# A change to a kernel

A Trainium2 kernel in Tile. Each change is traced through the code before it is run; then its result is given, and at the end why.

## The inputs

From the reference program:

~~~python
kernel_name = 'mk_cond_seq_d1_seqx_r4_1f72d1'
~~~

The reference program's inputs, by name, type and shape:

~~~text
x: float32 [16, 256, 288]
cond_1152: float32 [16, 288]
L0_cond_w_mod: float32 [288, 1728]
L0_cond_b_mod: float32 [1728]
L0_cond_w_qkv: float32 [288, 864]
L0_cond_b_qkv: float32 [864]
L0_cond_g_q: float32 [18]
L0_cond_g_k: float32 [18]
L0_cond_w_proj: float32 [288, 288]
L0_cond_b_proj: float32 [288]
L0_cond_w1: float32 [288, 1152]
L0_cond_b1: float32 [1152]
L0_cond_w2: float32 [1152, 288]
L0_cond_b2: float32 [288]
~~~

## The kernel

This version passes the check below. Parts that the changes do not touch are left out, as marked.

~~~python
from contextlib import ExitStack
import concourse.bass as bass
import concourse.tile as tile
from concourse import mybir
from concourse.masks import make_identity
from concourse._compat import with_exitstack
F32 = mybir.dt.float32
F32R = mybir.dt.float32r
F16 = mybir.dt.float16
I32 = mybir.dt.int32
AF = mybir.ActivationFunctionType
ALU = mybir.AluOpType
AX = mybir.AxisListType
PSUM = bass.MemoryType.PSUM
DRAM = bass.MemoryType.DRAM
P = 128
B, N, H = 16, 256, 288
HX = H + 64
HZ = 3 * P
NH, HD = 16, 18
MLP = 1152
NF = MLP // P
EPS = 1e-6
QKS = 4096.0
LOGIT_CAP = 40.0
class Block:
    def __init__(self, tc, args):
        self.tc, self.nc = tc, tc.nc
        (self.x, self.cT, self.w_mod, self.b_mod, self.w_qkv, self.b_qkv, self.g_q, self.g_k,
         self.w_proj, self.b_proj, self.w1, self.b1, self.w2, self.b2, self.out) = args
    def constants(self, ctx):
        tc, nc = self.tc, self.nc
        cp = ctx.enter_context(tc.tile_pool(name="const", bufs=1))
        self.ident = cp.tile([P, P], F32, name="ident")
        make_identity(nc, self.ident)
        self.ident16 = cp.tile([P, P], F16, name="ident16")
        nc.vector.tensor_copy(self.ident16, self.ident)
        self.eps = cp.tile([P, 1], F32, name="eps")
        nc.gpsimd.memset(self.eps, EPS)
        self.selrow = cp.tile([P, B, 32], F32, name="selrow")
        nc.gpsimd.memset(self.selrow, 1.0)
        nc.gpsimd.affine_select(out=self.selrow, in_=self.selrow, pattern=[[1, B], [0, 2], [-1, B]],
                                compare_op=ALU.is_equal, fill=0.0, base=0, channel_multiplier=0)
        self.lomask = cp.tile([P, 1], F32, name="lomask")
        nc.gpsimd.memset(self.lomask, 0.0)
        nc.gpsimd.memset(self.lomask[32:64, :], -1.0)
        nc.vector.tensor_reduce(self.lomask[96:128, :], self.ident[96:128, 112:128], AX.X, ALU.add,
                                negate=True)
        self.scf = [cp.tile([P, 3, B], F32, name=f"scf{i}") for i in range(2)]
        for t in self.scf:
            nc.gpsimd.memset(t, 1.0)
# ... lines 52 to 57 stand in the diff
        self.wp = (wp.tile([P, 2, H], F32R, name="wph"), wp.tile([P, 2, H], F32R, name="wpl"),
                   wp.tile([P, H], F32R, name="wpr"))
        self.w1s = (wp.tile([P, 2, MLP], F32R, name="w1h"), wp.tile([P, 2, MLP], F32R, name="w1l"),
                    wp.tile([P, MLP], F32R, name="w1r"))
# ... lines 62 to 73 stand in the diff
        nc.vector.tensor_scalar(mx, mx, 1e-30, None, ALU.max)
        rm = sp.tile([P, 1], F32, name="grec")
        nc.vector.reciprocal(rm, mx)
        nc.vector.tensor_scalar(self.ggn, gq, rm, None, ALU.mult)
        nc.vector.tensor_scalar(self.lscale, mx, HD ** -0.5 / (QKS * QKS), None, ALU.mult)
# ... lines 79 to 126 stand in the diff
            nc.vector.tensor_scalar(s, s, 1.0, None, ALU.add)
            nc.vector.reciprocal(s, s)
            nc.vector.tensor_tensor(s, s, c, ALU.mult)
    def mod_rows(self, s, wm):
        nc, p = self.nc, self.pools
# ... lines 132 to 139 stand in the diff
        return mod
    def mod_features(self, s, wm):
        nc, p = self.nc, self.pools
        mod = self.mod_rows(s, wm)
        nc.vector.tensor_copy(mod[:, H:HX].rearrange("p (r d) -> p r d", d=32),
                              mod[:, 256:H].unsqueeze(1).to_broadcast([B, 2, 32]))
        tp = p["w"].tile([P, 512], F32, name="pst", tag="w")
        tpv = tp[:, 0:48].rearrange("p (c b) -> p c b", b=B)
        for c in range(3):
            rows = 96 if c == 2 else P
            nc.tensor.transpose(tpv[0:rows, c, :], mod[:, c * P:c * P + rows], self.ident[0:B, 0:B])
        if s in (1, 4):
            scf = self.scf[s // 3]
            nc.vector.tensor_copy(scf[:, 0:2, :], tpv[:, 0:2, :])
            nc.vector.tensor_copy(scf[0:96, 2, :], tpv[0:96, 2, :])
            return None
        dup = p["tmp"].tile([P, 3, 2, B], F32, name="shl", tag="tmp")
        nc.gpsimd.memset(dup[:, 2, :, :], 0.0)
        nc.gpsimd.memset(dup[96:97, 2, :, :], 1.0)
        for c, rows in ((0, P), (1, P), (2, 32)):
# ... lines 160 to 220 stand in the diff
                               reason="activation tables")
    def table(self, name):
        ins = self.nc.scalar.preload_act_table_set(name)
        for a in self.tabled:
            self.order(ins, a)
        self.tabled, self.loaded = [], ins
    def act(self, *a, **k):
        ins = self.nc.scalar.activation(*a, **k)
        self.order(ins, self.loaded)
        self.tabled.append(ins)
    def rstd(self, var, n, inv, gain, tag):
        nc, pool = self.nc, self.pools["tiny"]
        v, h, y, t = (pool.tile([P, n], F32, name=f"{k}_{tag}", tag=f"{k}_{tag}") for k in "vhyt")
        nc.vector.tensor_scalar(v, var, inv, EPS, ALU.mult, ALU.add)
        nc.vector.tensor_scalar(y.bitcast(I32), v.bitcast(I32), -0.5, float(0x5F3759DF), ALU.mult, ALU.add)
        nc.vector.tensor_scalar(h, v, -0.5, None, ALU.mult)
        for k in range(3):
            nc.vector.tensor_tensor(t, y, y, ALU.mult)
            nc.vector.tensor_tensor(t, t, h, ALU.mult)
            nc.vector.scalar_tensor_tensor(y, t, 1.5, y, ALU.add, ALU.mult)
        if gain != 1.0:
            nc.vector.tensor_scalar(y, y, gain, None, ALU.mult)
        return y
    def stats(self, src, mv, t, tag):
        nc = self.nc
        st = self.pools["tiny"].tile([P, 6], F32, name="st_" + tag, tag="st_" + tag)
        nc.vector.bn_stats(st, src[:, t, 0:H])
        nc.vector.bn_aggr(mv[:, t, :], st)
    def norm(self, src, mv, b, tag):
        nc, p = self.nc, self.pools
        r = self.rstd(mv[:, :, 1], 2, 1.0, 1.0, tag)
        w = src.shape[2]
        z = p["z"].tile([P, 2, HZ], F32, name="z", tag="z_" + tag)
        nc.gpsimd.tensor_copy(z[:, :, HX:HZ], self.selrow[:, b:b + 1, :].to_broadcast([P, 2, 32]))
        for t in range(2):
            nc.vector.tensor_scalar(z[:, t, 0:w], src[:, t, :], mv[:, t, 0:1], r[:, t:t + 1],
                                    ALU.subtract, ALU.mult)
        if w == H:
# ... lines 259 to 283 stand in the diff
        wh, wl, wr = w
        return ([(xh[:, c, :], wh[:, c, :]) for c in range(2)] + [(xh[:, c, :], wl[:, c, :]) for c in range(2)]
                + [(xl[:, c, :], wh[:, c, :]) for c in range(2)] + [(xh[:, 2, :], wr)])
    def load(self, b):
        nc, p = self.nc, self.pools
        x = p["x"].tile([P, 2, HX], F32, name="x", tag="x")
        xv = self.x[b].rearrange("(t p) h -> p t h", p=P)
        nc.sync.dma_start(out=x[:, :, 0:H], in_=xv)
        for c in range(H, HX, 32):
            nc.sync.dma_start(out=x[:, :, c:c + 32], in_=xv[:, :, 256:H])
        self.xs[b] = x
    def load_gates(self, b):
        ga = self.pools["ga"].tile([P, H], F32, name="ga", tag="ga")
        self.nc.sync.dma_start(out=ga, in_=self.rows[b, 0, :].partition_broadcast(P))
        gl = self.pools["gl"].tile([P, 2, H], F32, name="gl", tag="gl")
        self.nc.sync.dma_start(out=gl, in_=self.rows[b, 1:3, :].partition_broadcast(P))
        self.gs[b] = ga, gl
    def stage_a0(self, b):
        x = self.xs[b]
        mv = self.pools["tiny"].tile([P, 2, 2], F32, name="mv_n1", tag="mv_n1")
        for t in range(2):
# ... lines 305 to 378 stand in the diff
            mx = p["tiny"].tile([P, NH], F32, name="mx", tag="mx")
            for j in range(8):
                s = p["s"].tile([P, 2, 2, N], F32, name="s", tag="s")
                for h in range(2):
                    nc.tensor.matmul(s[:, h, 0, :], lhsT=qt[64 * h:64 * h + 54, j, t * P:t * P + P],
# ... lines 384 to 391 stand in the diff
        va = self.va[b % 2]
        rows = 56 if self.exact_max else 54
        ot = p["ot"].tile([P, 4, N], F32, name="ot", tag="ot")
        es = {}
        def scores(j):
            s = p["s"].tile([P, 2, 2, N], F32, name="s", tag="s")
            for m in range(2):
                for h in range(2):
                    nc.tensor.matmul(s[:, h, m, :], lhsT=kt[64 * h:64 * h + rows, j, m * P:m * P + P],
                                     rhs=qt[64 * h:64 * h + rows, j, :], start=True, stop=True)
            e = p["e"].tile([P, 2, 2, N], F32, name="e", tag="e")
            with self.tc.high_priority(offset=400):
                self.act(e, s, AF.Exp, scale=self.lscale)
            es[j] = e
        scores(0)
        yield
        scores(1)
        yield
        for g in range(4):
            for j in (2 * g + 2, 2 * g + 3):
                if j < 8:
                    scores(j)
                    yield
            po = p["w"].tile([P, 512], F32, name="po", tag="w")
            for m in range(2):
                for i in range(4):
                    nc.tensor.matmul(po[32 * i:32 * i + 32, 0:N], lhsT=va[:, m, 4 * g + i, :],
                                     rhs=es[2 * g + i // 2][:, i % 2, m, :], start=(m == 0), stop=(m == 1),
                                     tile_position=(0, 32 * i), skip_group_check=True)
                if m == 1:
                    nc.vector.tensor_copy(ot[:, g, :], po[:, 0:N])
                yield
        self.ots[b] = ot
    def stage_c1(self, b):
        nc, p = self.nc, self.pools
        ot = self.ots.pop(b)
        for t in range(2):
            pt = p["w"].tile([P, NH, 32], F32, name="pto", tag="w")
# ... lines 430 to 432 left out
            rs = p["tiny"].tile([P, NH], F32, name="rs", tag="rs")
# ... lines 434 to 440 left out
    def stage_c2(self, b):
        nc, p = self.nc, self.pools
        self.ots[b] = []
        for t in range(2):
            pt = p["w"].tile([P, 512], F32, name="pto2", tag="w")
            for c in range(3):
                nc.tensor.transpose(pt[:, c * P:c * P + P], self.os[t][:, c * P:c * P + P], self.ident)
            ptv = pt[:, 0:3 * P].rearrange("p (c d) -> p c d", d=P)
            hi = p["o"].tile([P, 3, P], F32R, name="oh", tag="oh")
            lo = p["o"].tile([P, 2, P], F32R, name="ol", tag="ol")
            nc.scalar.activation(hi, ptv, AF.Copy)
            nc.vector.tensor_tensor(lo, ptv[:, 0:2, :], hi[:, 0:2, :].bitcast(F32), ALU.subtract)
            nc.vector.tensor_tensor(hi[64:96, 2, :], ptv[64:96, 2, :], hi[64:96, 2, :].bitcast(F32), ALU.subtract)
            self.ots[b].append((hi, lo))
            yield
    def stage_c3(self, b):
        nc, p = self.nc, self.pools
        x, (ga, gl) = self.xs.pop(b), self.gs[b]
        x1 = p["x1"].tile([P, 2, H], F32, name="x1", tag="x1")
        mv = p["tiny"].tile([P, 2, 2], F32, name="mv_n2", tag="mv_n2")
        for t in range(2):
            pp = p["w"].tile([P, 512], F32, name="pproj", tag="w")
            tm = self.terms(self.ots[b][t], self.wp)
            for i, (xx, ww) in enumerate(tm):
                nc.tensor.matmul(pp[:, 0:H], lhsT=xx, rhs=ww, start=(i == 0), stop=(i == len(tm) - 1))
            tmp = p["tmp"].tile([P, H], F32, name="tmp", tag="tmp")
            nc.vector.tensor_tensor(tmp, pp[:, 0:H], ga, ALU.mult)
            nc.vector.tensor_tensor(x1[:, t, :], tmp, x[:, t, 0:H], ALU.add)
            self.stats(x1, mv, t, "n2")
            yield
        del self.ots[b]
        self.z2s[b] = self.norm(x1, mv, b, "n2")
        for t in range(2):
# ... lines 474 to 481 stand in the diff
        hh = p["h"].tile([P, NF, N], F32R, name="hh", tag="hh")
        hl = p["h"].tile([P, NF, N], F32R, name="hl", tag="hl")
        tm = self.terms(xt, self.w1s)
        for f0 in range(0, NF, 2):
            n = min(2, NF - f0)
            pf = p["w"].tile([P, 2, N], F32, name="pf", tag="w")
            for f in range(n):
                c0 = (f0 + f) * P
                for i, (xx, ww) in enumerate(tm):
                    nc.tensor.matmul(pf[:, f, :], lhsT=ww[:, c0:c0 + P], rhs=xx, start=(i == 0),
                                     stop=(i == len(tm) - 1))
                if f < n - 1:
                    yield
            hr = p["hr"].tile([P, 2, N], F32, name="hr", tag="hr")
            with self.tc.high_priority(offset=400):
                self.act(hr[:, 0:n, :], pf[:, 0:n, :], AF.Gelu_apprx_tanh)
                self.act(hh[:, f0:f0 + n, :], pf[:, 0:n, :], AF.Gelu_apprx_tanh)
            nc.gpsimd.tensor_tensor(hl[:, f0:f0 + n, :], hr[:, 0:n, :], hh[:, f0:f0 + n, :].bitcast(F32), ALU.subtract)
            yield
        self.hs[b] = (hh, hl)
    def stage_e(self, b, t):
        nc, p = self.nc, self.pools
        hh, hl = self.hs[b]
        wh, wl = self.w2s
        x1, gl = self.x1s[b], self.gs[b][1]
        py = p["w"].tile([P, 512], F32, name="py", tag="w")
        k = 0
        for (hx, wx) in ((hh, wh), (hh, wl), (hl, wh)):
            for f in range(NF):
                nc.tensor.matmul(py[:, 0:H], lhsT=hx[:, f, t * P:t * P + P], rhs=wx[:, f, :],
                                 start=(k == 0), stop=(k == 3 * NF - 1))
                k += 1
                if k % 3 == 0 and k < 3 * NF:
                    yield
        tmp = p["tmp"].tile([P, H], F32, name="tmp", tag="tmp")
        nc.vector.tensor_tensor(tmp, py[:, 0:H], gl[:, 0, :], ALU.mult)
        yo = p["yo"].tile([P, H], F32, name="yo", tag="yo")
        nc.gpsimd.tensor_tensor(yo, tmp, x1[:, t, :], ALU.add)
        nc.sync.dma_start(out=self.out[b, t * P:t * P + P, :], in_=yo)
# ... lines 521 to 526 stand in the diff
        pre = "m" if exact_max else "f"
# ... lines 528 to 557 stand in the diff
        for g in gens:
            for _ in g:
                pass
    @staticmethod
    def mix(script, **gens):
# ... lines 563 to 604 stand in the diff
            yield from g
@with_exitstack
def dit_block_kernel(ctx: ExitStack, tc: tile.TileContext, *args):
# ... lines 608 to 615 stand in the diff
        k.blocks(False)
    with cmp.Else():
        k.blocks(True)
_INS = ["x", "cond_1152", "L0_cond_w_mod", "L0_cond_b_mod", "L0_cond_w_qkv", "L0_cond_b_qkv", "L0_cond_g_q",
        "L0_cond_g_k", "L0_cond_w_proj", "L0_cond_b_proj", "L0_cond_w1", "L0_cond_b1", "L0_cond_w2", "L0_cond_b2"]
_OUTS = [((B, N, H), "float32")]
def kernel(**inputs):
    import numpy as _np
# ... lines 624 to 629 left out
    for name in _INS:
# ... lines 631 to 633 left out
        args.append(nc.dram_tensor(f"in_{name}_dram", a.shape, _mybir.dt.from_np(a.dtype), kind="ExternalInput").ap())
    for i, (shape, dtype) in enumerate(_OUTS):
        dt = _mybir.dt.from_np(_np.dtype(dtype))
        args.append(nc.dram_tensor(f"out_{i}_dram", shape, dt, kind="ExternalOutput").ap())
# ... lines 638 to 641 left out
~~~

## The check

Each version is built for the chip and then run in the instruction-level simulator with its race detector on. The run must end, and the outputs must be finite and agree with the reference within bounds. A version can fail by a data race, a semaphore race, a deadlock, NaN or inf, wrong values, a read of memory that it has not written, or a refusal by the build. The simulator fills memory that was never written with NaN and refuses most reads of bytes that still belong to an earlier tile. Tile gives a tile its slot at its first write; tiles of one tag take their slots in the order in which the code first writes them, while other ready work may be reordered; a deadlock over slots is found when the kernel is built.

## Change 1, to the kernel above

~~~diff
--- before.py
+++ after.py
@@ -52,6 +52,16 @@
         self.ggn = cp.tile([P, HD], F32, name="ggn")
         self.lscale = cp.tile([P, 1], F32, name="lscale")
         self.flag = cp.tile([1, 1], I32, name="flag")
+        self.va = [cp.tile([P, 2, NH, 32], F32, name=f"va{i}") for i in range(2)]
+        self.stacks = cp.tile([P, 2, 2, NH, 64], F16, name="stacks")
+        self.os = [cp.tile([P, HZ], F32, name=f"o{i}") for i in range(2)]
+        for v in self.va:
+            nc.gpsimd.memset(v, 1.0)
+        nc.gpsimd.memset(self.stacks[:, :, 0, :, :], 0.0)
+        nc.gpsimd.memset(self.stacks[:, :, 1, :, :], 8192.0)
+        for o in self.os:
+            nc.gpsimd.tensor_copy(o[:, HX:HZ], self.selrow[:, 0, :])
+        self.sg = cp.tile([P, 3, B], F32, name="sg")
         wp = ctx.enter_context(tc.tile_pool(name="weights", bufs=1))
         self.wq = (wp.tile([P, 2, 3 * H], F32R, name="wqh"), wp.tile([P, 2, 3 * H], F32R, name="wql"),
                    wp.tile([P, 3 * H], F32R, name="wqr"))
@@ -62,12 +72,14 @@
         self.w2s = (wp.tile([P, NF, H], F32R, name="w2h"), wp.tile([P, NF, H], F32R, name="w2l"))
         dp = ctx.enter_context(tc.tile_pool(name="scratch", bufs=1, space=DRAM))
         self.rows = dp.tile([B, 3, H], F32, name="rows")
+    def load_gains(self, pool):
+        nc = self.nc
+        self.gq = pool.tile([P, HD], F32, name="gq")
+        self.gk = pool.tile([P, HD], F32, name="gk")
+        nc.sync.dma_start(out=self.gq, in_=self.g_q.partition_broadcast(P))
+        nc.sync.dma_start(out=self.gk, in_=self.g_k.partition_broadcast(P))
     def gains(self, sp):
-        nc = self.nc
-        gq = sp.tile([P, HD], F32, name="gq")
-        gk = sp.tile([P, HD], F32, name="gk")
-        nc.sync.dma_start(out=gq, in_=self.g_q.partition_broadcast(P))
-        nc.sync.dma_start(out=gk, in_=self.g_k.partition_broadcast(P))
+        nc, gq, gk = self.nc, self.gq, self.gk
         nc.vector.tensor_tensor(gq, gq, gk, ALU.mult)
         mx = sp.tile([P, 1], F32, name="gmax")
         nc.vector.tensor_reduce(mx, gq, AX.X, ALU.max, apply_absolute_value=True)
@@ -79,48 +91,51 @@
         fl = sp.tile([1, 1], F32, name="fl")
         nc.vector.tensor_scalar(fl, mx[0:1, :], LOGIT_CAP / HD ** 0.5, None, ALU.is_le)
         nc.vector.tensor_copy(self.flag, fl)
-    def stage(self, cols, tag="e"):
-        return self.pools[tag].tile([P, cols], F32, name="stage", tag=tag)
-    def load_weight(self, w, bias, c0, c1, tags=("e", "e", "e")):
+    def load_weight(self, w, bias, st, rows=1):
         nc = self.nc
-        st = [self.stage(c1 - c0, t) for t in tags]
         for c in range(2):
-            nc.sync.dma_start(out=st[c], in_=w[c * P:c * P + P, c0:c1])
+            nc.sync.dma_start(out=st[c], in_=w[c * P:c * P + P, :])
         for k in range(3):
-            nc.sync.dma_start(out=st[2][32 * k:32 * k + 32, :], in_=w[256:288, c0:c1])
-        nc.sync.dma_start(out=st[2][96:97, :], in_=bias[c0:c1].unsqueeze(0))
-        return st
+            nc.sync.dma_start(out=st[2][32 * k:32 * k + 32, :], in_=w[256:288, :])
+        nc.sync.dma_start(out=st[2][96:96 + rows, :], in_=bias.partition_broadcast(rows))
     def split(self, hi, lo, src):
         self.nc.scalar.activation(hi, src, AF.Copy)
         self.nc.gpsimd.tensor_tensor(lo, src, hi.bitcast(F32), ALU.subtract)
-    def finish_rest(self, st, dst, lhs, cols, step):
-        nc, p = self.nc, self.pools
-        for c0 in range(0, cols, step):
-            pt = p["w"].tile([P, 512], F32, name="pst", tag="w")
-            for i, (l, c) in enumerate(lhs):
-                nc.tensor.matmul(pt[96:128, :step], lhsT=l, rhs=st[c][0:l.shape[0], c0:c0 + step],
-                                 start=(i == 0), stop=(i == len(lhs) - 1))
-            nc.vector.tensor_copy(st[2][96:128, c0:c0 + step], pt[96:128, :step])
-        nc.scalar.activation(dst, st[2], AF.Copy)
-        for r0, r1 in ((32, 64), (96, 128)):
-            nc.vector.scalar_tensor_tensor(dst[r0:r1, :], dst[r0:r1, :].bitcast(F32), self.lomask[r0:r1, :],
-                                           st[2][r0:r1, :], ALU.mult, ALU.add)
-    def load_mod(self, s, tag="e"):
+    def bias_rows(self, st, lhs, cols, step):
+        nc, p = self.nc, self.pools
+        for c0 in range(0, cols, 2 * step):
+            n = min(2, (cols - c0) // step)
+            pt = p["s"].tile([P, 2, 512], F32, name="pbias", tag="s")
+            for h in range(n):
+                a = c0 + h * step
+                for i, (l, c) in enumerate(lhs):
+                    nc.tensor.matmul(pt[96:128, h, 0:step], lhsT=l, rhs=st[c][0:l.shape[0], a:a + step],
+                                     start=(i == 0), stop=(i == len(lhs) - 1))
+            nc.vector.tensor_copy(st[2][96:128, c0:c0 + n * step].rearrange("p (h d) -> p h d", d=step),
+                                  pt[96:128, 0:n, 0:step])
+    def split_rest(self, st, dst):
+        nc, p = self.nc, self.pools
+        t = p["e"].tile([P, dst.shape[1]], F32R, name="resthi", tag="e")
+        nc.scalar.activation(t, st[2], AF.Copy)
+        nc.vector.scalar_tensor_tensor(dst, t.bitcast(F32), self.lomask, st[2], ALU.mult, ALU.add)
+    def load_mod(self, parts, st):
         nc = self.nc
-        st = self.stage(3 * H, tag).rearrange("p (c h) -> p c h", h=H)
-        c0, c1 = s * H, s * H + H
-        nc.sync.dma_start(out=st[:, 0:2, :], in_=self.w_mod[0:256, c0:c1].rearrange("(c p) h -> p c h", p=P))
-        nc.sync.dma_start(out=st[0:32, 2, :], in_=self.w_mod[256:288, c0:c1])
-        nc.sync.dma_start(out=st[32:33, 2, :], in_=self.b_mod[c0:c1].unsqueeze(0))
-        return st
-    def silu(self):
+        wv, bv = self.w_mod.rearrange("p (s h) -> p s h", h=H), self.b_mod.rearrange("(s h) -> s h", h=H)
+        st = [t[:, 0:2 * H].rearrange("p (s h) -> p s h", h=H) for t in st]
+        for c in range(2):
+            nc.sync.dma_start(out=st[c], in_=wv[c * P:c * P + P, parts, :])
+        nc.sync.dma_start(out=st[2][0:32, :, :], in_=wv[256:288, parts, :])
+        nc.sync.dma_start(out=st[2][32:33, :, :], in_=bv[parts, :].unsqueeze(0))
+        return [[t[0:r, k, :] for t, r in zip(st, (P, P, 33))] for k in range(2)]
+    def load_cond(self, pool):
         nc = self.nc
-        ct = self.one.tile([P, 3, B], F32, name="ct")
-        nc.vector.memset(ct, 1.0)
+        ct = self.ct = pool.tile([P, 3, B], F32, name="ct")
+        nc.gpsimd.memset(ct, 1.0)
         nc.sync.dma_start(out=ct[:, 0:2, :], in_=self.cT[0:256, :].rearrange("(c p) b -> p c b", p=P))
         nc.sync.dma_start(out=ct[0:32, 2, :], in_=self.cT[256:288, :])
-        sg = self.sg = self.one.tile([P, 3, B], F32, name="sg")
-        nc.vector.memset(sg, 1.0)
+    def silu(self):
+        nc, ct, sg = self.nc, self.ct, self.sg
+        nc.gpsimd.memset(sg, 1.0)
         for rows, sl in ((P, slice(0, 2)), (32, slice(2, 3))):
             s, c = sg[0:rows, sl, :], ct[0:rows, sl, :]
             self.act(s, c, AF.Exp, scale=-1.0)
@@ -132,8 +147,7 @@
         mod = p["yo"].tile([B, HX], F32, name="mod", tag="yo")
         pt = p["w"].tile([P, 512], F32, name="pst", tag="w")
         for c in range(3):
-            rows = 33 if c == 2 else P
-            nc.tensor.matmul(pt[0:B, 0:H], lhsT=self.sg[0:rows, c, :], rhs=wm[0:rows, c, :],
+            nc.tensor.matmul(pt[0:B, 0:H], lhsT=self.sg[0:wm[c].shape[0], c, :], rhs=wm[c],
                              start=(c == 0), stop=(c == 2))
         add = 1.0 if s in (1, 4) else 0.0
         nc.vector.tensor_scalar(mod[:, 0:H], pt[0:B, 0:H], add, None, ALU.add)
@@ -160,61 +174,94 @@
             nc.vector.tensor_copy(dup[0:rows, c, :, :],
                                   tpv[0:rows, c, :].unsqueeze(1).to_broadcast([rows, 2, B]))
         return [(dup[0:97 if c == 2 else P, c, :, :].rearrange("p t b -> p (t b)"), c) for c in range(3)]
+    def first(self):
+        tc, nc = self.tc, self.nc
+        with ExitStack() as ctx:
+            self.pools = {n: ctx.enter_context(tc.tile_pool(name="p" + n, bufs=bufs)) for n, bufs in (
+                ("one", 1), ("x", 1), ("tiny", 2), ("z", 1), ("xtn1", 1), ("qk", 2), ("sq", 2), ("tmp", 2), ("yo", 2),
+                ("e", 1))}
+            self.pools["w"] = ctx.enter_context(tc.tile_pool(name="pw", bufs=4, space=PSUM))
+            self.pools["s"] = ctx.enter_context(tc.tile_pool(name="ps", bufs=2, space=PSUM))
+            p, one = self.pools, self.pools["one"]
+            self.load_gains(one)
+            self.load_cond(one)
+            wm = one.tile([P, 3, 2 * H], F32, name="wm")
+            wm0, wm1 = self.load_mod(slice(0, 2), [wm[:, c, :] for c in range(3)])
+            self.load(0)
+            wt = one.tile([P, 3, 3 * H], F32, name="wqraw")
+            wt = [wt[:, c, :] for c in range(3)]
+            self.load_weight(self.w_qkv, self.b_qkv, wt)
+            self.gains(one)
+            self.silu()
+            self.mod_features(1, wm1)
+            shl = self.mod_features(0, wm0)
+            self.stage_a0(0)
+            for c in range(3):
+                rows = 97 if c == 2 else P
+                v = wt[c][0:rows, 0:2 * H].rearrange("p (h d) -> p h d", d=HD)
+                m = p["tiny"].tile([P, 2 * NH], F32, name="wmean", tag="wmean")[0:rows, :]
+                nc.vector.tensor_reduce(m, v, AX.X, ALU.add)
+                nc.vector.tensor_scalar(m, m, -1.0 / HD, None, ALU.mult)
+                nc.vector.tensor_tensor(v, v, m.unsqueeze(2).to_broadcast([rows, 2 * NH, HD]), ALU.add)
+                if c < 2:
+                    self.split(self.wq[0][:, c, :], self.wq[1][:, c, :], wt[c])
+            self.run(self.stage_a1(0))
+            self.bias_rows(wt, shl, 3 * H, 432)
+            self.split_rest(wt, self.wq[2])
+            self.run(self.stage_a2(0))
     def prologue(self):
         nc, p = self.nc, self.pools
-        self.silu()
-        wm1, wm0 = self.load_mod(1), self.load_mod(0)
-        wqs = self.load_weight(self.w_qkv, self.b_qkv, 0, 3 * H, ("e", "e", "ot"))
-        self.load(0)
-        wm4, wm3 = self.load_mod(4, "qk"), self.load_mod(3)
         self.load(1)
-        self.load(2)
-        self.mod_features(1, wm1)
-        shl = self.mod_features(0, wm0)
-        self.stage_a0(0)
-        for c in range(3):
-            rows = 97 if c == 2 else P
-            v = wqs[c][0:rows, 0:2 * H].rearrange("p (h d) -> p h d", d=HD)
-            m = p["tiny"].tile([P, 2 * NH], F32, name="wmean", tag="t_qk")[0:rows, :]
-            nc.vector.tensor_reduce(m, v, AX.X, ALU.add)
-            nc.vector.tensor_scalar(m, m, -1.0 / HD, None, ALU.mult)
-            nc.vector.tensor_tensor(v, v, m.unsqueeze(2).to_broadcast([rows, 2 * NH, HD]), ALU.add)
-            if c < 2:
-                self.split(self.wq[0][:, c, :], self.wq[1][:, c, :], wqs[c])
-        self.run(self.stage_a1(0))
-        self.finish_rest(wqs, self.wq[2], shl, 3 * H, 432)
-        self.mod_features(4, wm4)
-        shl = self.mod_features(3, wm3)
-        self.run(self.stage_a2(0))
-        self.stage_a2b(0)
-        w1t = self.load_weight(self.w1, self.b1, 0, MLP)
-        for c in range(2):
-            self.split(self.w1s[0][:, c, :], self.w1s[1][:, c, :], w1t[c])
-        self.stage_a0(1)
-        self.finish_rest(w1t, self.w1s[2], shl, MLP, 384)
-        self.run(self.stage_a1(1))
-        wps = self.load_weight(self.w_proj, self.b_proj, 0, H)
-        for c in range(2):
-            self.split(self.wp[0][:, c, :], self.wp[1][:, c, :], wps[c])
-        one = self.one.tile([P, 32], F32, name="onel")
-        nc.gpsimd.memset(one, 0.0)
-        nc.gpsimd.memset(one[96:97, :], 1.0)
-        self.finish_rest(wps, self.wp[2], [(one[0:97, :], 2)], H, H)
+        ms = [p["x1"].tile([P, 2 * H], F32, name="stage", tag="x1") for _ in range(2)]
+        ms.append(p["z"].tile([P, 2 * HZ], F32, name="stage", tag="z_n2"))
+        wm2, wm5 = self.load_mod(slice(2, 6, 3), ms)
         b2r = self.one.tile([B, H], F32, name="b2r")
         nc.sync.dma_start(out=b2r, in_=self.b2.partition_broadcast(B))
-        for s in (2, 5):
-            mod = self.mod_rows(s, self.load_mod(s))
+        hh = p["h"].tile([P, 2, MLP], F32, name="stage", tag="hh")
+        hl = p["h"].tile([P, 2 * MLP], F32, name="stage", tag="hl")
+        w1t = [hh[:, 0, :], hh[:, 1, :], hl[:, 0:MLP]]
+        wpt = [hl[:, MLP + c * H:MLP + c * H + H] for c in range(3)]
+        self.run(self.stage_a3(0))
+        self.load(0)
+        self.load_weight(self.w_proj, self.b_proj, wpt, 32)
+        self.load_weight(self.w1, self.b1, w1t)
+        self.load(2)
+        self.stage_a0(1)
+        self.attention = self.stage_b(0)
+        self.mix("bb", b=self.attention)
+        self.run(self.stage_a1(1))
+        for s, wm in ((2, wm2), (5, wm5)):
+            mod = self.mod_rows(s, wm)
             nc.sync.dma_start(out=self.rows[:, s // 3, :], in_=mod[:, 0:H])
             if s == 5:
                 gb = p["tmp"].tile([B, H], F32, name="gb", tag="tmp")
                 nc.vector.tensor_tensor(gb, mod[:, 0:H], b2r, ALU.mult)
                 nc.sync.dma_start(out=self.rows[:, 2, :], in_=gb)
+        for c in range(2):
+            self.split(self.wp[0][:, c, :], self.wp[1][:, c, :], wpt[c])
+        self.split_rest(wpt, self.wp[2])
+        ms = [p["x1"].tile([P, 2 * H], F32, name="stage", tag="x1") for _ in range(2)]
+        ms.append(p["z"].tile([P, 2 * HZ], F32, name="stage", tag="z_n2"))
+        wm3, wm4 = self.load_mod(slice(3, 5), ms)
+        self.late = (wm3, wm4, w1t)
+    def mlp_weights(self):
+        nc, p = self.nc, self.pools
+        wm3, wm4, w1t = self.late
+        self.mod_features(4, wm4)
+        shl = self.mod_features(3, wm3)
+        for c in range(2):
+            self.split(self.w1s[0][:, c, :], self.w1s[1][:, c, :], w1t[c])
+        self.bias_rows(w1t, shl, MLP, 384)
+        t = p["h"].tile([P, MLP], F32R, name="resthi", tag="hl")
+        nc.scalar.activation(t, w1t[2], AF.Copy)
+        nc.vector.scalar_tensor_tensor(self.w1s[2], t.bitcast(F32), self.lomask, w1t[2], ALU.mult, ALU.add)
         w2v = self.w2.rearrange("(f p) h -> p f h", p=P)
-        for f0 in range(0, NF, 3):
-            w2t = self.stage(3 * H).rearrange("p (f h) -> p f h", h=H)
-            nc.sync.dma_start(out=w2t, in_=w2v[:, f0:f0 + 3, :])
-            self.split(self.w2s[0][:, f0:f0 + 3, :], self.w2s[1][:, f0:f0 + 3, :], w2t)
-        self.run(self.stage_a3(0))
+        for f0, f1, tag in ((0, 8, "hh"), (8, 9, "hl")):
+            w2t = p["h"].tile([P, 8, H], F32, name="stage", tag=tag)[:, 0:f1 - f0, :]
+            nc.sync.dma_start(out=w2t, in_=w2v[:, f0:f1, :])
+            for f in range(f0, f1, 4):
+                fe = min(f + 4, f1)
+                self.split(self.w2s[0][:, f:fe, :], self.w2s[1][:, f:fe, :], w2t[:, f - f0:fe - f0, :])
     def order(self, later, earlier):
         self.tc.add_manual_dep(later.ins, earlier.ins.name,
                                mybir.DependencyInfo(mybir.DependencyClass.NoSync, mybir.DependencyReason.DATA),
@@ -259,25 +306,28 @@
             nc.vector.tensor_copy(z[:, :, H:HX].rearrange("p t (r d) -> p t r d", d=32),
                                   z[:, :, 256:H].unsqueeze(2).to_broadcast([P, 2, 2, 32]))
         return z
-    def transpose_split(self, z, b, sc, tag):
-        nc, p = self.nc, self.pools
-        p01 = p["w"].tile([P, 2, N], F32, name="p01", tag="w")
-        p2 = p["w"].tile([P, 512], F32, name="p2", tag="w")
-        for c in range(3):
-            for t in range(2):
-                dst = p2[:, t * P:t * P + P] if c == 2 else p01[:, c, t * P:t * P + P]
-                nc.tensor.transpose(dst, z[:, t, c * P:c * P + P], self.ident)
+    def transpose_split(self, z, b, sc, tag, out):
+        nc, p = self.nc, self.pools
         xt = p["xt" + tag]
         hi = xt.tile([P, 3, N], F32R, name="xh", tag="xh_" + tag)
         lo = xt.tile([P, 2, N], F32R, name="xl", tag="xl_" + tag)
+        p01 = p["w"].tile([P, 2, N], F32, name="p01", tag="w")
+        for c in range(2):
+            for t in range(2):
+                nc.tensor.transpose(p01[:, c, t * P:t * P + P], z[:, t, c * P:c * P + P], self.ident)
         for c in range(2):
             nc.scalar.activation(hi[:, c, :], p01[:, c, :], AF.Copy, scale=sc[:, c, b:b + 1])
             nc.vector.scalar_tensor_tensor(lo[:, c, :], p01[:, c, :], sc[:, c, b:b + 1],
                                            hi[:, c, :].bitcast(F32), ALU.mult, ALU.subtract)
+        yield
+        p2 = p["w"].tile([P, 512], F32, name="p2", tag="w")
+        for t in range(2):
+            nc.tensor.transpose(p2[:, t * P:t * P + P], z[:, t, 2 * P:3 * P], self.ident)
         nc.scalar.activation(hi[:, 2, :], p2[:, 0:N], AF.Copy, scale=sc[:, 2, b:b + 1])
         nc.vector.scalar_tensor_tensor(hi[64:96, 2, :], p2[64:96, 0:N], sc[64:96, 2, b:b + 1],
                                        hi[64:96, 2, :].bitcast(F32), ALU.mult, ALU.subtract)
-        return hi, lo
+        out[b] = hi, lo
+        yield
     @staticmethod
     def terms(x, w):
         xh, xl = x
@@ -305,74 +355,57 @@
             self.stats(x, mv, t, "n1")
         self.z1s[b] = self.norm(x, mv, b, "n1")
     def stage_a1(self, b):
-        self.x0s[b] = self.transpose_split(self.z1s.pop(b), b, self.scf[0], "n1")
-        yield
+        return self.transpose_split(self.z1s.pop(b), b, self.scf[0], "n1", self.x0s)
     def stage_a2(self, b):
         nc, p = self.nc, self.pools
         xt = self.x0s.pop(b)
         va = self.va[b % 2]
-        qk = p["qk"].tile([P, 2, 2 * H], F32, name="qk", tag="qk")
-        ss = p["tiny"].tile([P, 64], F32, name="ss", tag="ss")
+        tm = self.terms(xt, self.wq)
         for t in range(2):
             pa = [p["w"].tile([P, 512], F32, name="pqkv", tag="w") for _ in range(2)]
-            sq = p["sq"].tile([P, 2 * H], F32, name="sq", tag="sq")
-            tm = self.terms(xt, self.wq)
             for i, (xx, ww) in enumerate(tm):
                 for h in range(2):
                     nc.tensor.matmul(pa[h][:, 0:432], lhsT=xx[:, t * P:t * P + P],
-                                     rhs=ww[:, h * 432:h * 432 + 432],
-                                     start=(i == 0), stop=(i == len(tm) - 1))
+                                     rhs=ww[:, h * 432:h * 432 + 432], start=(i == 0), stop=(i == len(tm) - 1))
                 if i == len(tm) - 1:
-                    for src, c0, c1 in ((pa[0][:, 0:432], 0, 432), (pa[1][:, 0:144], 432, 576)):
-                        nc.vector.tensor_copy(qk[:, t, c0:c1], src)
+                    qk = p["qk"].tile([P, 2 * H], F32, name="qk", tag="qk")
+                    nc.vector.tensor_copy(qk[:, 0:432], pa[0][:, 0:432])
+                    nc.vector.tensor_copy(qk[:, 432:576], pa[1][:, 0:144])
                     nc.vector.tensor_copy(va[:, t, :, 0:HD],
                                           pa[1][:, 144:432].rearrange("p (h d) -> p h d", d=HD))
-                    nc.gpsimd.tensor_tensor(sq, qk[:, t, :], qk[:, t, :], ALU.mult)
-                    nc.vector.tensor_reduce(ss[:, 32 * t:32 * t + 32],
-                                            sq.rearrange("p (h d) -> p h d", d=HD), AX.X, ALU.add)
+                    self.stack(qk, t)
                 yield
-        self.qks[b] = (qk, ss)
-    def stage_a2b(self, b):
-        nc = self.nc
-        qk, ss = self.qks.pop(b)
-        r = self.rstd(ss, 64, 1.0 / HD, QKS, "qk")
-        qs, ks = self.qs, self.ks
-        for t in range(2):
-            q3 = qk[:, t, 0:H].rearrange("p (h d) -> p h d", d=HD)
-            k3 = qk[:, t, H:2 * H].rearrange("p (h d) -> p h d", d=HD)
-            for v3, o in ((k3, 16), (q3, 0)):
-                rr = r[:, 32 * t + o:32 * t + o + 16].unsqueeze(2).to_broadcast([P, NH, HD])
-                nc.vector.tensor_tensor(v3, v3, rr, ALU.mult)
-            nc.gpsimd.tensor_tensor(k3, k3, self.ggn.unsqueeze(1).to_broadcast([P, NH, HD]), ALU.mult)
-            qd = qs[:, t, :, 0:36].rearrange("p h (r d) -> p h r d", d=HD)
-            nc.scalar.activation(qd, q3.unsqueeze(2).to_broadcast([P, NH, 2, HD]), AF.Copy)
-            nc.vector.tensor_tensor(qs[:, t, :, 36:54], q3, qs[:, t, :, 0:HD], ALU.subtract)
-            kd = ks[:, t, :, 0:54].rearrange("p h (r d) -> p h r d", d=HD)
-            nc.scalar.activation(kd[:, :, 0:3:2, :], k3.unsqueeze(2).to_broadcast([P, NH, 2, HD]), AF.Copy)
-            nc.vector.tensor_tensor(ks[:, t, :, 18:36], k3, ks[:, t, :, 0:HD], ALU.subtract)
+    def stack(self, qk, t):
+        nc, p = self.nc, self.pools
+        sq = p["sq"].tile([P, 2 * H], F32, name="sq", tag="sq")
+        nc.gpsimd.tensor_tensor(sq, qk, qk, ALU.mult)
+        ss = p["tiny"].tile([P, 32], F32, name="ss", tag="ss")
+        nc.vector.tensor_reduce(ss, sq.rearrange("p (h d) -> p h d", d=HD), AX.X, ALU.add)
+        r = self.rstd(ss, 32, 1.0 / HD, QKS, "qk")
+        q3 = qk[:, 0:H].rearrange("p (h d) -> p h d", d=HD)
+        k3 = qk[:, H:2 * H].rearrange("p (h d) -> p h d", d=HD)
+        for v3, o in ((k3, 16), (q3, 0)):
+            nc.vector.tensor_tensor(v3, v3, r[:, o:o + 16].unsqueeze(2).to_broadcast([P, NH, HD]), ALU.mult)
+        nc.gpsimd.tensor_tensor(k3, k3, self.ggn.unsqueeze(1).to_broadcast([P, NH, HD]), ALU.mult)
+        qs, ks = self.stacks[:, t, 0, :, :], self.stacks[:, t, 1, :, :]
+        qd = qs[:, :, 0:36].rearrange("p h (r d) -> p h r d", d=HD)
+        nc.scalar.activation(qd, q3.unsqueeze(2).to_broadcast([P, NH, 2, HD]), AF.Copy)
+        nc.vector.tensor_tensor(qs[:, :, 36:54], q3, qs[:, :, 0:HD], ALU.subtract)
+        kd = ks[:, :, 0:54].rearrange("p h (r d) -> p h r d", d=HD)
+        nc.scalar.activation(kd[:, :, 0:3:2, :], k3.unsqueeze(2).to_broadcast([P, NH, 2, HD]), AF.Copy)
+        nc.vector.tensor_tensor(ks[:, :, 18:36], k3, ks[:, :, 0:HD], ALU.subtract)
     def stage_a3(self, b):
-        p = self.pools
-        qt = p["qt"].tile([P, 8, N], F16, name="qt", tag="qt")
-        kt = p["qt"].tile([P, 8, N], F16, name="kt", tag="kt")
-        for half in range(2):
-            self.stack_transposes(self.ks, kt, half)
-            yield
-            self.stack_transposes(self.qs, qt, half)
-            yield
+        qkt = self.pools["qt"].tile([P, NH, N], F16, name="qkt", tag="qkt")
+        self.stack_transposes(qkt)
         if self.exact_max:
-            self.row_max(qt, kt)
-            for half in range(2):
-                self.stack_transposes(self.qs, qt, half)
-        self.qts[b] = (qt, kt)
-    def stack_transposes(self, src, dst, half):
-        nc, p = self.nc, self.pools
-        pt = p["w"].tile([P, 4, N], F16, name="ptr", tag="w")
-        for j in range(4):
-            for t in range(2):
-                h = 8 * half + 2 * j
-                nc.tensor.transpose(pt[:, j, t * P:t * P + P],
-                                    src[:, t, h:h + 2, :].rearrange("p h d -> p (h d)"), self.ident16)
-        nc.vector.tensor_copy(dst[:, 4 * half:4 * half + 4, :], pt)
+            self.row_max(qkt[:, 0:8, :], qkt[:, 8:16, :])
+            self.stack_transposes(qkt)
+        self.qts[b] = (qkt[:, 0:8, :], qkt[:, 8:16, :])
+        yield
+    def stack_transposes(self, qkt):
+        for t in range(2):
+            self.nc.sync.dma_start_transpose(out=qkt[:, :, t * P:t * P + P],
+                                             in_=self.stacks[:, t, :, :, :].rearrange("p a h d -> p (a h d)"))
     def row_max(self, qt, kt):
         nc, p = self.nc, self.pools
         for t in range(2):
@@ -384,8 +417,9 @@
                                      rhs=kt[64 * h:64 * h + 54, j, :], start=True, stop=True)
                 nc.vector.tensor_reduce(mx[:, 2 * j:2 * j + 2], s[:, :, 0, :], AX.X, ALU.max)
             nc.vector.tensor_scalar(mx, mx, -2.0 ** -13, None, ALU.mult)
-            nc.vector.tensor_copy(self.qs[:, t, :, 54:55], mx.unsqueeze(2))
-            nc.vector.tensor_tensor(self.qs[:, t, :, 55:56], mx.unsqueeze(2), self.qs[:, t, :, 54:55], ALU.subtract)
+            qs = self.stacks[:, t, 0, :, :]
+            nc.vector.tensor_copy(qs[:, :, 54:55], mx.unsqueeze(2))
+            nc.vector.tensor_tensor(qs[:, :, 55:56], mx.unsqueeze(2), qs[:, :, 54:55], ALU.subtract)
     def stage_b(self, b):
         nc, p = self.nc, self.pools
         qt, kt = self.qts.pop(b)
@@ -474,8 +508,7 @@
             nc.gpsimd.tensor_tensor(x1[:, t, :], x1[:, t, :], gl[:, 1, :], ALU.add)
         self.x1s[b] = x1
     def stage_c4(self, b):
-        self.x2s[b] = self.transpose_split(self.z2s.pop(b), b, self.scf[1], "n2")
-        yield
+        return self.transpose_split(self.z2s.pop(b), b, self.scf[1], "n2", self.x2s)
     def stage_d(self, b):
         nc, p = self.nc, self.pools
         xt = self.x2s.pop(b)
@@ -521,6 +554,9 @@
         yield
     EXP = "exp_and_others"
     GELU = "gelu_apprx_tanh_and_others"
+    def state(self):
+        for n in ("z1s", "xs", "gs", "x0s", "qts", "ots", "z2s", "x1s", "x2s", "hs"):
+            setattr(self, n, {})
     def blocks(self, exact_max):
         tc, nc = self.tc, self.nc
         self.exact_max = exact_max
@@ -528,30 +564,17 @@
         with ExitStack() as ctx:
             def pool(n, bufs, **k):
                 return ctx.enter_context(tc.tile_pool(name=pre + n, bufs=bufs, reuse_waits="tile", **k))
-            one = self.one = pool("one", 1)
-            self.va = [one.tile([P, 2, NH, 32], F32, name=f"va{i}") for i in range(2)]
-            self.qs = one.tile([P, 2, NH, 64], F16, name="qs")
-            self.ks = one.tile([P, 2, NH, 64], F16, name="ks")
-            self.os = [one.tile([P, HZ], F32, name=f"o{i}") for i in range(2)]
-            for v in self.va:
-                nc.gpsimd.memset(v, 1.0)
-            nc.gpsimd.memset(self.qs, 0.0)
-            nc.gpsimd.memset(self.ks, 8192.0)
-            for o in self.os:
-                nc.gpsimd.tensor_copy(o[:, HX:HZ], self.selrow[:, 0, :])
-            self.pools = {
-                "x": pool("x", 3), "ga": pool("ga", 2), "gl": pool("gl", 3), "tiny": pool("tiny", 2), "z": pool("z", 1), "xtn1": pool("xtn1", 2), "xtn2": pool("xtn2", 1), "o": pool("o", 2),
-                "qk": pool("qk", 1), "sq": pool("sq", 1), "x1": pool("x1", 3), "tmp": pool("tmp", 2), "yo": pool("yo", 2),
-                "qt": pool("qt", 1), "ot": pool("ot", 1), "e": pool("e", 4), "h": pool("h", 1), "hr": pool("hr", 2),
-                "w": pool("w", 4, space=PSUM), "s": pool("s", 2, space=PSUM),
-            }
-            for n in ("z1s", "qks", "xs", "gs", "x0s", "qts", "ots", "z2s", "x1s", "x2s", "hs"):
-                setattr(self, n, {})
-            self.tabled = []
+            self.one = pool("one", 1)
+            self.pools = {n: pool(n, bufs) for n, bufs in (
+                ("x", 3), ("ga", 2), ("gl", 2), ("tiny", 2), ("z", 1), ("xtn1", 1), ("xtn2", 1), ("o", 2), ("qk", 2),
+                ("sq", 1), ("x1", 2), ("tmp", 2), ("yo", 2), ("qt", 1), ("ot", 1), ("e", 4), ("h", 1), ("hr", 3))}
+            self.pools["w"] = pool("w", 4, space=PSUM)
+            self.pools["s"] = pool("s", 2, space=PSUM)
+            self.state()
+            self.tabled, self.loaded = [], self.first_table
             with tc.manual_schedule(engines={mybir.EngineType.PE}):
-                self.table(self.EXP)
                 self.prologue()
-                for b in range(B + 2):
+                for b in range(B + 1):
                     self.period(b)
     @staticmethod
     def run(*gens):
@@ -563,42 +586,40 @@
         for ch in script:
             if ch in gens and gens[ch] is not None:
                 next(gens[ch], None)
+    def stage(self, st, b, *a):
+        return st(b, *a) if 0 <= b < B else iter(())
     def period(self, b):
-        def stage(st, k, *a):
-            return st(k, *a) if 0 <= k < B else iter(())
-        bb, a2 = stage(self.stage_b, b), stage(self.stage_a2, b + 1)
-        e = self.chain(stage(self.stage_e, b - 2, 0), stage(self.stage_e, b - 2, 1))
-        d = stage(self.stage_d, b - 1)
-        a3 = stage(self.stage_a3, b + 1)
+        st = self.stage
+        bb, a2, c4 = self.attention, st(self.stage_a2, b + 1), st(self.stage_c4, b - 1)
+        d = st(self.stage_d, b - 1)
+        e = self.chain(st(self.stage_e, b - 1, 0), st(self.stage_e, b - 1, 1))
         if b < B:
             self.load_gates(b)
         if b + 2 < B:
             self.stage_a0(b + 2)
-        a1 = stage(self.stage_a1, b + 2)
-        self.mix("bbaaaaaababbabbabbabbabbabaabb", b=bb, a=a2)
-        self.run(bb, a2)
+        self.mix(self.MIX_B, b=bb, a=a2, c=c4)
+        self.run(bb, a2, c4)
+        if b == 0:
+            self.mlp_weights()
+        if b + 1 < B:
+            self.run(self.stage_a3(b + 1))
         if b + 3 < B:
             self.load(b + 3)
-        for script, st in (("eececeee", self.stage_c1), ("cececee", self.stage_c2)):
-            c = stage(st, b)
-            self.mix(script, c=c, e=e)
-            self.run(c)
-        self.run(stage(self.stage_c4, b - 1))
-        c = stage(self.stage_c3, b)
-        self.mix("cece", c=c, e=e)
-        self.run(c)
-        self.run(a1)
-        if b + 1 < B:
-            self.stage_a2b(b + 1)
-        self.run(e)
-        if 0 <= b - 1 < B:
+        has_mlp = 0 <= b - 1 < B
+        if has_mlp:
             self.table(self.GELU)
-        self.mix("ddddddd", d=d)
-        self.mix("aa", a=a3)
-        self.run(d)
-        if 0 <= b - 1 < B:
+        c = self.chain(st(self.stage_c1, b), st(self.stage_c2, b))
+        self.mix(self.MIX_D, c=c, d=d)
+        self.run(c, d)
+        if has_mlp and b < B:
             self.table(self.EXP)
-        self.run(a3)
+        bb = self.attention = st(self.stage_b, b + 1)
+        c, a1 = st(self.stage_c3, b), st(self.stage_a1, b + 2)
+        self.mix(self.MIX_E, c=c, e=e, a=a1, b=bb)
+        self.run(c, e, a1)
+    MIX_B = "ababababacbabcababababababab"
+    MIX_D = "ddcdcddcdcddd"
+    MIX_E = "cacaeeeeeeeeeebeebeeeeee"
     @staticmethod
     def chain(*gens):
         for g in gens:
@@ -608,8 +629,12 @@
     nc = tc.nc
     k = Block(tc, args)
     k.constants(ctx)
-    with tc.tile_pool(name="gains", bufs=1) as sp:
-        k.gains(sp)
+    k.tabled = []
+    k.state()
+    k.table(k.EXP)
+    k.first_table = k.loaded
+    with tc.manual_schedule(engines={mybir.EngineType.PE}):
+        k.first()
     ok = nc.values_load(k.flag[0:1, 0:1], min_val=0, max_val=1,
                         skip_runtime_bounds_check_because="result of a comparison")
     with tc.If(ok == 1) as cmp:
~~~

### Trace

1. The diff, hunk by hunk.
 - `constants`: `va`, `stacks` (F16 [P,2,2,16,64]), `os` and `sg` move into the const pool, with their memsets.
 - `gains`: the loads split off into `load_gains`.
 - Weight loading: `stage` and `finish_rest` go; `bias_rows` (PSUM tag "s"), `split_rest` (tag "e") and a two-part `load_mod` arrive; `ct` and `sg` fills move to GpSimd.
 - `mod_rows`: takes `wm` as a list of three slices.
 - `first`: new phase with its own pools before the `If`.
 - `prologue`, `mlp_weights`: raw weights staged in tags "x1", "z_n2", "hh", "hl".
 - `transpose_split`: becomes a generator writing `out[b]`.
 - `stage_a2`, `stack`, `stage_a3`: per-t stacking, DMA transposes into one `qkt`.
 - `row_max`: `self.qs` becomes a view of `stacks`.
 - `blocks`, `period`: pool counts, table handling, stage order.

2. Does SBUF still hold everything? Per partition: const about 23 KB (`va` 8192, `stacks` 8192, `os` 3072, `selrow` 2048, the rest small). Weights 17280 + 5760 + 23040 + 20736 = 66816. Branch pools: x 8448, ga 2304, gl 4608, tiny about 2 KB, z 6144, xt 10240, o 5120, qk 4608, sq 2304, x1 4608, tmp 2304, yo 2816, qt 8192, ot 4096, e 16384, h 18432, hr 6144, one 1152, near 110000. The total is about 200000 bytes, 195 KiB, under the roughly 208 KiB usable that the Trainium skill's SBUF page gives. PSUM: w takes 4 banks, s is 4 KiB times 2, also 4 banks: eight in all.

3. Is `lomask` right over all 128 rows in `split_rest`? It is 0 by memset, -1 on 32:64, and on 96:128 it is the negated row sum of `ident[96:128, 112:128]`: 0 for 96 to 111, -1 for 112 to 127. So `dst = t*lomask + st[2]` gives the rounded value on 0:32 and 64:96, and the residual on 32:64 and 112:128. For w_proj, `load_weight(..., wpt, 32)` fills rows 96:128 with the bias, so `t` has no unwritten row. `os` gets `selrow[:, 0, :]`, ones at 0 and 16, hence rows 96 and 112: hi plus lo. For w_qkv only row 96 is loaded, but `bias_rows` writes 96:128 before `split_rest`. Sound.

4. `bias_rows` loops. For 864 columns with step 432: c0=0, n=2, one pass. For 1152 with step 384: c0=0, n=2, then c0=768, n=1. Each `pt[96:128, h, 0:step]` stays in one bank (1728 or 1536 bytes). The copy into `st[2][96:128]` follows the matmuls that read row 96 of those columns. Correct.

5. `load_mod(slice(2, 6, 3))` names parts 2 and 5; `slice(3, 5)` names 3 and 4; the unpacking agrees. `sg[0:33, 2, :]` meets `wm[2]` of 33 rows, whose row 32 holds the bias; row 32 of `sg` keeps the 1.0 of its memset, since the activation covers rows 0:32. Correct.

6. Transpose layout. The input is [128, 2048] with columns (a, h, d), 16 blocks of 128; block 8a + h//2, row 64(h%2) + d. `qkt[:, 0:8]` is q and `qkt[:, 8:16]` is k, as `stage_b` indexes them. F16 meets the two-byte rule, and both transposes are issued from SP, a single stream, so the DMA page's warning about two transposing streams is not met. No fault in the mapping.

7. Tags "x1" (2 slots) and "z_n2" (1 slot) as staging. The first `ms` set is read by `mod_rows(2)` and `mod_rows(5)`. The second set is loaded afterwards, and is read in `mlp_weights` at b=0, before `stage_c3(0)` first writes a real `x1` or its z. No reader of a staged tile needs the new tile that takes its slot, so release precedes reuse.

8. Tag "h" pool: `("h", 1)`, so one slot each for "hh" and "hl". In `prologue`:
 `hh = p["h"].tile([P, 2, MLP], ..., tag="hh")`
 `hl = p["h"].tile([P, 2 * MLP], ..., tag="hl")`
 `w1t = [hh[:, 0, :], hh[:, 1, :], hl[:, 0:MLP]]`.
 Thus `w1t[2]` lies in the only "hl" slot. `wpt` also lies in `hl` and is finished within the prologue.

9. Now `mlp_weights` by hand. The splits read `w1t[0]` and `w1t[1]`, the last but for `bias_rows` of the "hh" tile. `bias_rows` reads and writes `w1t[2]`. Then:
 `t = p["h"].tile([P, MLP], F32R, name="resthi", tag="hl")`
 `nc.scalar.activation(t, w1t[2], AF.Copy)`
 `nc.vector.scalar_tensor_tensor(self.w1s[2], t.bitcast(F32), self.lomask, w1t[2], ALU.mult, ALU.add)`.
 The question: where does `t` get its bytes? Its first write is the activation, which needs the sole "hl" slot. That slot is held by the staging tile until its last accessor finishes. Its accessors include this very activation, as a source, and the following `scalar_tensor_tensor`, which also needs `t`. So the activation waits for a release that waits for the activation.

10. Can anything open the cycle? A second slot would, but `pool(n, bufs)` gets 1 for "h". The tile is not re-staged elsewhere: no line copies `w1t[2]` out before `t`. Reordering cannot help, since the read of `w1t[2]` and the write of `t` are one instruction. The smaller size of `t` does not matter, since tiles of one tag share slots by tag. Contrast `split_rest`, which puts the same temporary in tag "e", away from its source. The cycle closes, in both branches, at `if b == 0: self.mlp_weights()`.

11. Remaining places. The extra "e" tile in the prologue sits after scores(0) and scores(1); with 4 slots even strict rotation only makes the Exp of scores(3) wait for `po` matmuls that need es[0] and es[1], already made. `load(3)` waits for `x` of batch 0, freed by `stage_c3(0)`, whose gates were loaded earlier. `self.loaded = self.first_table` orders against an instruction outside the `If`; the printed lines do not show how the builder treats that edge.

12. Weighing. Layouts, masks and space hold up. The temporary `t` in tag "hl" asks for the one slot its own source occupies, on every schedule, and a cycle over slots is found when the kernel is built. The forecast is a deadlock, met before any value is computed; the only rival is a build refusal over the cross-block edge, which nothing printed supports.

Verdict before the run: it deadlocks (chance of passing: 3 in 100).

### Result

The version deadlocked.

~~~text
DeadlockException: Deadlock detected!
Tile gl_1510 (needed by I-1511, InstDMACopy from kernel.py::349) is waiting for a slot of tag 'gl' (without tag= or offset=, a tile's tag is its name) of pool 'fgl' (bufs=2); all of that tag's slots are held by gl_1000, gl_604.
Tile resthi_858 (needed by I-859, InstActivation from kernel.py::256) is waiting for a slot of tag 'hl' of pool 'fh' (bufs=1); all of that tag's slots are held by stage_489.
Tile z_1535 (needed by I-1536, InstTensorCopy from kernel.py::301) is waiting for a slot of tag 'z_n1' of pool 'fz' (bufs=1); all of that tag's slots are held by z_1025.
Tile ga_2018 (needed by I-2019, InstDMACopy from kernel.py::347) is waiting for a slot of tag 'ga' (without tag= or offset=, a tile's tag is its name) of pool 'fga' (bufs=2); all of that tag's slots are held by ga_1508, ga_998.
Tile x_1226 (needed by I-1227, InstDMACopy from kernel.py::341) is waiting for a slot of tag 'x' (without tag= or offset=, a tile's tag is its name) of pool 'fx' (bufs=3); all of that tag's slots are held by x_475, x_509, x_874.
Tile z_2011 (needed by I-2012, InstTensorCopy from kernel.py::301) is waiting for a slot of tag 'z_n2' of pool 'fz' (bufs=1); all of that tag's slots are held by z_1501.
If the tiles on a line above must be live at the same time, raise bufs= for their tag or give some of them another tag.
  line 663, in kernel: with _tile.TileContext(nc) as tc:
~~~

## Trying a fix

Step 9 found it: `resthi_858` waits for the one `hl` slot of `fh` (bufs=1), held by `stage_489`, which contains its source `w1t[2]`. The `gl`, `z`, `ga` and `x` lines are later waiters. `t` needs another slot; `hh` has no reader left after `bias_rows`.

~~~diff
--- before.py
+++ after.py
@@ -253,5 +253,5 @@
             self.split(self.w1s[0][:, c, :], self.w1s[1][:, c, :], w1t[c])
         self.bias_rows(w1t, shl, MLP, 384)
-        t = p["h"].tile([P, MLP], F32R, name="resthi", tag="hl")
+        t = p["h"].tile([P, MLP], F32R, name="resthi", tag="hh")
         nc.scalar.activation(t, w1t[2], AF.Copy)
         nc.vector.scalar_tensor_tensor(self.w1s[2], t.bitcast(F32), self.lomask, w1t[2], ALU.mult, ALU.add)
~~~

The splits and `bias_rows` end the use of the raw `hh` tile before `t` is written, and neither needs `t`. The next `hh` tile, the first `w2t`, waits only for the `scalar_tensor_tensor`. At 4608 of the slot's 9216 bytes, `t` adds no space. Later periods fit their counts by hand. The remaining risk is a hidden fault in the DMA transposes or the table edge across the `If`, neither yet simulated. Chance of passing: 80 in 100.

The patched version passed the check.

The pass confirms the cure: tag "hh" gives `t` a slot that its source does not hold, and change 1 with that one tag altered builds, and its outputs agree with the reference. A run takes only one branch of the `If`, so the other branch is built but not exercised by that run, and the patched version was not run on a chip. The patch gives up one overlap: the load of the first `w2t` now also waits for the `scalar_tensor_tensor`. A tag of its own would avoid that wait for more space.

## Why change 1 failed

The rule that decides the case comes from the message: tiles of one tag share its `bufs` slots, and tiles that must be live together need more slots or another tag. Before the change, `finish_rest` wrote `dst` straight from `st[2]` and corrected it in place, so no temporary competed with the staging tile for a slot.

On a chip. The build stops while the instructions are being ordered, so no program exists and nothing reaches a chip.

The trace in hindsight. Steps 8 to 10 decided it, and the message confirms the pair they named. Step 10's "in both branches" is shown by the message only for the "f" pools; the pass shows that the patched version builds with both branches. Step 1 slips on two points that do not bear on the result: the tile `sg` moves into `constants`, but its memset stays in `silu`; and the `os` tiles are filled in part by a `tensor_copy`, not by a memset.

Step 11's edge to `self.first_table` is settled: the patched version keeps it and passes, so step 12's rival, a build refusal over that edge, did not occur. Step 11's `load(3)` likely got its slot in the failing build, since `x_874` is a holder and `x_1226` is waiting.

To carry over. When a tile is given a shared tag, count the earlier tiles of that tag that are still used by the instruction that first writes it, or by one that must wait for that write. If they fill all `bufs` slots, the build deadlocks; with `bufs=1` a single such tile is enough.
